# A change to a kernel

A Trainium2 kernel in Tile for eight cores. Each change is traced through the code before it is run; then its result is given, and at the end why.

## The inputs

From the reference program:

~~~python
kernel_name = 'mk_prb_d2_jaxref_r8_509bee'
~~~

The reference program's inputs, by name, type and shape, before any split over the cores:

~~~text
L0_attn_encodings: bfloat16 [32, 256, 128]
L0_attn_attn_W: bfloat16 [128, 384]
L0_attn_attn_b: bfloat16 [384]
L0_attn_out_W: bfloat16 [128, 128]
L0_attn_out_b: bfloat16 [128]
L0_ffn_Wg: bfloat16 [8, 128]
L0_ffn_W1: bfloat16 [8, 512, 128]
L0_ffn_b1: bfloat16 [8, 512]
L0_ffn_W2: bfloat16 [8, 128, 512]
L0_ffn_b2: bfloat16 [8, 128]
L1_attn_W_qkv: bfloat16 [384, 128]
L1_ffn_shared_up: bfloat16 [512, 128]
L1_ffn_shared_gate: bfloat16 [512, 128]
L1_ffn_shared_down: bfloat16 [128, 512]
L1_ffn_routed_up: bfloat16 [7, 512, 128]
L1_ffn_routed_gate: bfloat16 [7, 512, 128]
L1_ffn_routed_down: bfloat16 [7, 128, 512]
L1_ffn_router_w: bfloat16 [7, 128]
~~~

## The kernel

This version passes the check below. Parts that the changes do not touch are left out, as marked.

~~~python
import concourse.bass as bass
import concourse.tile as tile
from concourse import mybir
from concourse.kernels.custom_comms.mesh import tile_mesh_allgather_device
F32 = mybir.dt.float32
BF = mybir.dt.bfloat16
HF = mybir.dt.float16
I32 = mybir.dt.int32
ALU = mybir.AluOpType
AF = mybir.ActivationFunctionType
AX = mybir.AxisListType
ET = mybir.EngineType
GROUP = [list(range(8))]
def input_shard_spec():
    return {"L0_attn_encodings": (("core_a", "core_b", "hbm"), None, None)}
def kernel(tc, ins, outs):
    nc = tc.nc
    out = outs[0]
    PE, ACT, DVE, POOL, SP = nc.tensor, nc.scalar, nc.vector, nc.gpsimd, nc.sync
    with tc.tile_pool(name="cst", bufs=1) as cst, \
         tc.tile_pool(name="wk", bufs=1) as wk, \
         tc.tile_pool(name="rot", bufs=3) as rot, \
         tc.tile_pool(name="drm", bufs=1, space=bass.MemoryType.DRAM) as drm, \
         tc.tile_pool(name="psA", bufs=2, space=bass.MemoryType.PSUM) as psA, \
         tc.tile_pool(name="psB", bufs=2, space=bass.MemoryType.PSUM) as psB, \
         tc.tile_pool(name="psC", bufs=2, space=bass.MemoryType.PSUM) as psC, \
         tc.manual_schedule(engines={ET.PE, ET.Activation, ET.DVE, ET.Pool}):
        def pm(shape, dt=F32, name="m"):
            return psB.tile(shape, dt, name=name, tag="m")
        def pl(shape, dt=F32, name="s"):
            return psA.tile(shape, dt, name=name, tag="s", bufs=2, offset=0)
        def pa(shape, dt=F32, name="acc"):
            return psC.tile(shape, dt, name=name, tag="acc")
        def sb(shape, dt, name, tag=""):
            return cst.tile(shape, dt, name=name, tag=tag or name)
# ... lines 36 to 80 left out
        def warm(n):
            if not wps:
                wps.append(pa([128, 512], name="wp"))
            wp = wps[0]
            for _ in range(n):
                PE.matmul(wp[:], wz[:, 0:128], wz[:], start=True, stop=True)
# ... lines 87 to 108 left out
        for j in range(4):
            POOL.memset(om[:, j, 8 * j:8 * j + 8], 1.0)
        Pts = [sb([128, 2, 384], BF, f"Pt{i}") for i in range(6)]
        ident = sb([128, 128], BF, "ident")
        utri = sb([128, 128], HF, "utri")
# ... lines 114 to 118 left out
        def consts2():
            POOL.tensor_copy(ident[:], idf[:])
            POOL.memset(utri[:], 1.0)
            POOL.affine_select(out=utri[:], in_=utri[:], compare_op=ALU.is_gt, fill=0.0, base=0,
                               pattern=[[1, 128]], channel_multiplier=-1)
            POOL.iota(iotas[:], pattern=[[1, 64], [0, 8]], base=1000, channel_multiplier=0,
# ... lines 125 to 133 left out
        def vcopy(o, i):
            DVE.tensor_copy(o, i)
        def acopy(o, i):
            ACT.activation(o, i, AF.Copy)
        def ln_stats(src, cs, tag):
            n = len(cs)
            st = wk.tile([128, n, 6], F32, name=tag + "st")
            mv = wk.tile([128, n, 2], F32, name=tag + "mv")
            for i, c in enumerate(cs):
                DVE.bn_stats(out=st[:, i, :], in_=src[:, c, :])
            for i in range(n):
                DVE.bn_aggr(out=mv[:, i, :], in_=st[:, i, :])
            return mv
        def ln_apply(src, dst, cs, mv, rstd):
            for i, c in enumerate(cs):
                DVE.tensor_scalar(dst[:, c, :], src[:, c, :], mv[:, i, 0:1], rstd[:, i:i + 1],
                                  ALU.subtract, ALU.mult)
        class Route:
            def __init__(self, n, ne, tag, eps, gp):
                self.n, self.ne, self.tag, self.eps, self.gp = n, ne, tag, eps, gp
                self.mask = self.t([128, n, 8], "mask", HF)
                if ne < 8:
                    POOL.memset(self.mask[:], 0.0)
            def t(self, shape, name, dt=F32):
                return wk.tile(shape, dt, name=self.tag + name)
            def bc(self, a):
                return a.unsqueeze(2).to_broadcast([128, self.n, self.ne])
# ... lines 161 to 174 left out
            def scaled(self, rstd):
                self.dr = self.t([128, self.n, self.ne], "dr")
                DVE.tensor_tensor(self.dr[:], self.d[:], self.bc(rstd), ALU.mult)
            def rank(self):
                n = self.n
                mflat = self.mask[:].rearrange("p c e -> p (c e)")
                self.rp = pm([128, 2, n * 8], name="rp")
                PE.matmul(self.rp[:, 0, :], utri[:], mflat, start=True, stop=True)
                PE.matmul(self.rp[:, 1, :], onesq[:], mflat, start=True, stop=True)
            def slots(self):
                n, gp = self.n, self.gp
                mx = self.mx = chk[:, 4:12] if self.ne == 8 else self.t([128, 8], "mx")[:]
                return [
                    lambda: DVE.scalar_tensor_tensor(gp[:, :, 8:16], self.mask[:], 1000.0,
                                                     self.rp[:, 0, :].rearrange("p (c e) -> p c e", e=8),
                                                     ALU.mult, ALU.add),
                    lambda: DVE.reduce_max(mx, self.rp[:, 1, :].rearrange("p (c e) -> p e c", e=8), axis=AX.X),
                ]
            def spill(self):
                n, gp, mx = self.n, self.gp, self.mx
                top = self.t([128, 1], "top")
                hs = self.hs = self.t([128, 8], "hs")
                hb = hs[:].unsqueeze(1).to_broadcast([128, n, 8])
                v, p7 = self.t([128, n, 8], "v"), self.t([128, n], "p7")
                return [
                    lambda: DVE.tensor_tensor(mx, mx, etie[:], ALU.subtract),
                    lambda: DVE.reduce_max(top[:], mx, axis=AX.X),
                    lambda: DVE.tensor_scalar(hs[:], mx, top[:], None, ALU.is_ge),
                    lambda: DVE.tensor_tensor(v[:], gp[:, :, 8:16], hb, ALU.mult),
                    lambda: DVE.reduce_sum(p7[:], v[:], axis=AX.X),
                    lambda: DVE.tensor_scalar_add(gp[:, :, 15], p7[:], -64.0),
                ]
            def spill_index(self):
                ei, es = self.t([128, 8], "ei"), self.t([128, 1], "es")
                ex = self.ex = self.t([128, 1], "ex", I32)
                return [
                    lambda: DVE.tensor_tensor(ei[:], self.hs[:], etie[:], ALU.mult),
                    lambda: DVE.reduce_sum(es[:], ei[:], axis=AX.X),
                    lambda: DVE.tensor_scalar_mul(ex[:], es[:], 64.0),
                ]
            def expw(self):
                self.E = self.t([128, self.n, self.ne], "E")
                ACT.activation(self.E[:], self.dr[:], AF.Exp)
            def weights(self):
                n, ne, gp = self.n, self.ne, self.gp
# ... lines 220 to 243 left out
        class Dispatch:
            def __init__(self, gp, xn, xgT, PwT, name):
                self.gp, self.xn, self.xgT, self.PwT = gp, xn, xgT, PwT
                self.P, self.g, self.tp = {}, {}, {}
                self.gpT = sb([32, 4, 128], HF, name)
                self.rows_d = drm.tile([2, 32, 2, 128], HF, name=name + "d")
                self.rep = sb([128, 2, 16, 256], HF, name + "r", "reps")
            def build(self, c):
                P = rot.tile([128, 64, 8], HF, name="P", bufs=3)
                self.P[c] = P
                pb = self.gp[:, c, 8:16].unsqueeze(1).to_broadcast([128, 64, 8])
                DVE.tensor_tensor(P[:], iotas[:], pb, ALU.is_equal)
            def gather(self, c, bank=None):
                gp = bank or pm([128, 512], name="gp")
                self.g[c] = gp
                PE.matmul(gp[:], self.xn[:, c, :], self.P[c][:].rearrange("p s e -> p (s e)"), start=True, stop=True)
            def evac(self, c, eng):
                eng(self.xgT[:, :, c * 64:(c + 1) * 64], self.g[c][:].rearrange("p (s e) -> p e s", e=8))
            def rows(self, h):
                tp = pm([32, 2, 128], HF, name="tpg")
                for i in range(2):
                    b = 2 * h + i
                    PE.transpose(tp[:, i, :], self.gp[:, 2 * b:2 * b + 2, :].rearrange("p c v -> p (c v)"), idh[:])
                self.tp[h] = tp
            def rows_out(self, h):
                DVE.tensor_copy(self.gpT[:, 2 * h:2 * h + 2, :], self.tp[h][:])
            def rows_dma(self, h):
                SP.dma_start(out=self.rows_d[h], in_=self.gpT[:, 2 * h:2 * h + 2, :])
                for r in range(2):
                    src = self.rows_d[h, 16 * r:16 * r + 16].rearrange("v b t -> v (b t)")
                    SP.dma_start(out=self.rep[64 * r:64 * r + 64, h], in_=src.unsqueeze(0).to_broadcast([64, 16, 256]))
            def scatter(self, e, h, eng):
                out = self.PwT[:, e, 2 * h:2 * h + 2, :].rearrange("k b t -> k (b t)")
                if eng is DVE:
                    DVE.scalar_tensor_tensor(out, self.rep[:, h, 8 + e, :], scol[:], self.rep[:, h, e, :],
                                             ALU.is_equal, ALU.mult)
                else:
                    hot = rot.tile([128, 256], HF, name="hot", bufs=1)
                    POOL.tensor_scalar(hot[:], self.rep[:, h, 8 + e, :], scol[:], None, ALU.is_equal)
                    POOL.tensor_tensor(out, hot[:], self.rep[:, h, e, :], ALU.mult)
            def combine(self, o, b, e, y, bo, stop):
                for r in range(2):
                    PE.matmul(o[r][:, bo, :], self.PwT[64 * r:64 * r + 64, e, b, :], y[64 * r:64 * r + 64, :],
                              start=False, stop=stop, skip_group_check=True)
        tasks = {}
        def task(eng, name, dur, fn, deps=(), alloc=(), free=(), at=0.0):
            assert name not in tasks, name
            tasks[name] = dict(eng=eng, dur=dur, fn=fn, deps=list(deps), alloc=list(alloc), free=list(free), at=at,
                               idx=len(tasks), bias=0.0)
        def chain(name, ops, n, deps=(), alloc=(), free=()):
            box = []
            def first():
                box.extend(ops())
                assert len(box) == n
                box[0]()
            for i in range(n):
                task("DVE", name if i == n - 1 else f"{name}.{i}", 0.13, first if i == 0 else (lambda i=i: box[i]()),
                     deps if i == 0 else [f"{name}.{i - 1}"], alloc if i == 0 else (), free if i == n - 1 else ())
        def lat(a, b):
            return 0.2 if a["eng"] != b["eng"] else 0.12 if a["eng"] == "DVE" else 0.0
# ... lines 304 to 348 left out
                        need[a] = need.get(a, 0) + 1
                    for a, k in need.items():
                        f = sorted(freed[a])
                        if len(f) < k:
                            ok = False
                            break
                        st = max(st, f[k - 1])
                    if not ok:
                        continue
                    st = max(st, eng_t.get(e, 0.0))
                    key = (max(st, eng_t.get(e, 0.0) + 0.1), -rank[n] - t["bias"], t["idx"])
                    if e not in best or key < best[e][0]:
                        best[e] = (key, st, n)
                assert best, ("stuck", ready)
                _, st, n = min(best.values(), key=lambda b: b[1])
                t = tasks[n]
                for a in t["alloc"]:
                    freed[a].remove(min(freed[a]))
                if t["eng"] == "PE" and 0.5 < st < 36.0 and not started:
                    started = n == "base0"
                    pad = 2 if n == "lg0" else 0
                    warm(0 if started else pad + int((st - eng_t.get("PE", 0.6)) / (0.43 if st < 4.5 else 0.22)))
                fin = st + t["dur"]
                end[n] = fin
                eng_t[t["eng"]] = fin
                for a in t["free"]:
                    freed[a].append(fin + 0.2)
                ready.remove(n)
                del left[n]
                for u in t["users"]:
                    missing[u] -= 1
                    if missing[u] == 0:
                        ready.append(u)
                t["fn"]()
        xn = sb([128, 8, 128], HF, "xn")
        xT = sb([128, 4, 128, 2], HF, "xT")
        xTf = xT[:].rearrange("d b p r -> d (b p r)")
        xsTv = xsT[:, 0, :].rearrange("d (b p r) -> d b p r", p=128, r=2)
        wq = sb([128, 3, 128], BF, "wq")
        qT = sb([128, 1024], HF, "qT", "qT")
        km = [sb([128, 1024], HF, f"km{j}") for j in range(4)]
        bcol = sb([128, 2], F32, "bcol")
        bvb = sb([128, 1], BF, "bvb")
        abp = sb([1, 2, 128], BF, "abp")
        rs0 = sb([128, 8], F32, "rs0")
        wgh = sb([128, 2, 8], HF, "wgh")
        rwT = sb([128, 8], F32, "rwT")
        b1T = sb([128, 32], F32, "b1T")
        wvT = sb([128, 128], BF, "wvT")
        A1 = sb([128, 128], BF, "A1")
        crow = sb([1, 4, 128], BF, "crow")
        aT = sb([128, 4, 128, 2], HF, "aT")
        aTf = aT[:].rearrange("d b p r -> d (b p r)")
        chk = sb([128, 32], F32, "chk")
        POOL.memset(chk[:], 0.0)
        awr = aw[:].rearrange("k (h t d) -> k t h d", t=3, d=8)
        T = {}
        def cast_w(t):
            POOL.tensor_copy(wq[:, t, :].rearrange("k (h d) -> k h d", d=8), awr[:, t, :, :])
        def cast_b():
            for i, t in enumerate((0, 2)):
                POOL.tensor_copy(abp[:, i, :].rearrange("o (h d) -> o h d", d=8),
                                 ab[:].rearrange("o (h t d) -> o t h d", t=3, d=8)[:, t, :, :])
        def bias_cols():
            T["bp"] = pm([128, 512], name="bp")
            for i in range(2):
                PE.matmul(T["bp"][:, i:i + 1], abp[:, i, :], ones[:, 0:1], start=True, stop=True)
        def bias_out():
            DVE.tensor_copy(bcol[:, 0:2], T["bp"][:, 0:2])
            DVE.tensor_copy(bvb[:], T["bp"][:, 1:2])
        def stats0(b):
            T["mv", b] = ln_stats(x_sb, (2 * b, 2 * b + 1), f"l0{b}")
        def rstd0(b):
            lnv = wk.tile([128, 2], F32, name=f"l0lv{b}")
            ACT.activation(lnv[:], T["mv", b][:, :, 1], AF.Ln, bias=epsc[:])
            ACT.activation(rs0[:, 2 * b:2 * b + 2], lnv[:], AF.Exp, scale=-0.5)
        def apply0(b):
            ln_apply(x_sb, xn, (2 * b, 2 * b + 1), T["mv", b], rs0[:, 2 * b:2 * b + 2])
        def xT0(b):
            T["xT", b] = pm([128, 2, 128], HF, name="tp")
            for i in range(2):
                PE.transpose(T["xT", b][:, i, :], xn[:, 2 * b + i, :], idh[:])
        def xT0o(b, evac):
            evac(xT[:, b, :, :].rearrange("d p r -> d r p"), T["xT", b][:])
        def qk0(b):
            sl = slice(b * 256, (b + 1) * 256)
            T["qk", b] = pm([128, 2, 256], name="qk")
            PE.matmul(T["qk", b][:, 0, :], wq[:, 1, :], xTf[:, sl], start=True, stop=True)
            PE.matmul(T["qk", b][:, 1, :], wq[:, 0, :], xTf[:, sl], start=True, stop=True)
        def q0o(b):
            sl = slice(b * 256, (b + 1) * 256)
            if b == 0:
                ACT.activation(qT[:, sl], T["qk", b][:, 1, :], AF.Identity, bias=bcol[:, 0:1])
            else:
                DVE.tensor_scalar_add(qT[:, sl], T["qk", b][:, 1, :], bcol[:, 0:1])
        def km0o(b, js):
            sl = slice(b * 256, (b + 1) * 256)
            for j in js:
                DVE.tensor_scalar_mul(km[j][:, sl], T["qk", b][:, 0, :], mk[:, j:j + 1])
        def km0s(b):
            sl = slice(b * 256, (b + 1) * 256)
            for j in range(4):
                DVE.tensor_scalar_mul(km[j][:, sl], T["kT", b][:], mk[:, j:j + 1])
        def k0o(b):
            T["kT", b] = rot.tile([128, 256], HF, name="kT", bufs=1)
            vcopy(T["kT", b][:], T["qk", b][:, 0, :])
        def v0(b):
            vp = T["v", b] = pm([128, 2, 128], name="vp")
            for i in range(2):
                c = b * 2 + i
                PE.matmul(vp[:, i, :], xTf[:, c * 128:(c + 1) * 128], wq[:, 2, :], start=True, stop=True)
        def v0o(b):
            vv = T["v", b][:].rearrange("p c (i j d) -> p c i j d", j=4, d=8)
            for j in range(4):
                DVE.tensor_copy(vm[:, j, b * 2:b * 2 + 2, :, 8 * j:8 * j + 8], vv[:, :, :, j, :])
        units = [(b, j, g2) for b in range(4) for j in range(4) for g2 in range(2)]
        ops = {}
        def qk(u):
            b, j, g2 = units[u]
            q0 = b * 256
            S = T["S", u] = pl([128, 2, 512], name="S")
            for gi in range(2):
                rs = slice(32 * (g2 * 2 + gi), 32 * (g2 * 2 + gi) + 32)
                PE.matmul(S[:, gi, 0:128], km[j][rs, q0 + 128:q0 + 256], qT[rs, q0 + 128:q0 + 256],
                          start=True, stop=True)
            for gi in range(2):
                rs = slice(32 * (g2 * 2 + gi), 32 * (g2 * 2 + gi) + 32)
                PE.matmul(S[:, gi, 128:384], km[j][rs, q0:q0 + 128], qT[rs, q0:q0 + 256],
                          start=True, stop=True)
        def expS(u):
            ACT.activation(Pts[u % 6][:], T["S", u][:, :, 0:384], AF.Exp, scale=8.0 ** -0.5)
        def mask(u):
            dg = Pts[u % 6][:, :, 0:256].rearrange("p g (b k) -> p g b k", k=128)
            POOL.affine_select(out=dg, in_=dg, compare_op=ALU.is_ge, fill=0.0, base=0,
                               pattern=[[0, 2], [0, 2], [1, 128]], channel_multiplier=-1)
        def pv(t):
            b, j, _ = units[2 * t]
            if b not in ops:
                ops[b] = pa([128, 2, 256], name="op")
            op = ops[b]
            for blk in range(2):
                for w in range(2):
                    for i in range(4):
                        Pt = Pts[(2 * t + i // 2) % 6][:, i % 2, :]
                        lhsT = vm[:, j, 2 * b + blk, i, :] if w == 0 else om[:, j, :]
                        o = op[32 * i:32 * i + 32, w, 0:256] if blk == 0 else op[32 * i:32 * i + 32, w, 128:256]
                        PE.matmul(o, lhsT, Pt[:, 128:384] if blk == 0 else Pt[:, 0:128],
                                  start=(j == 0 and blk == 0 and w == 0), stop=(j == 3 and blk == 1),
                                  skip_group_check=True, tile_position=(0, 32 * i))
        def att_rec(b):
            lnd = rot.tile([128, 256], F32, name="lnd", bufs=2)
            ACT.activation(lnd[:], ops[b][:, 1, :], AF.Ln)
            rec = rot.tile([128, 256], F32, name="rec", bufs=2)
            ACT.activation(rec[:], lnd[:], AF.Exp, scale=-1.0)
            T["rec", b] = lnd, rec
        def att_out(b):
            lnd, rec = T["rec", b]
            DVE.tensor_tensor(aTf[:, b * 256:(b + 1) * 256], ops[b][:, 0, :], rec[:], ALU.mult)
            junk = rot.tile([128, 256], BF, name="junk", bufs=1)
            DVE.tensor_tensor_reduce(junk[:], lnd[:], lnd[:], 1.0 / 25.0, 0.0, ALU.mult, ALU.max, chk[:, b:b + 1])
        def centred(w, n, name):
            sm = wk.tile([n, 1], F32, name=name + "sm")
            DVE.reduce_sum(sm[:], w[:], axis=AX.X)
            DVE.tensor_scalar_mul(sm[:], sm[:], -1.0 / 128.0)
            T[name] = wk.tile([n, 128], F32, name=name + "wc")
            DVE.tensor_scalar_add(T[name][:], w[:], sm[:])
        def centredT(n, name):
            T[name + "T"] = pm([128, 8], name="tw")
            PE.transpose(T[name + "T"][:, 0:n], T[name][:], idf[0:n, 0:n])
        def wg_out():
            DVE.tensor_copy(wgh[:, 0, :], T["wgT"][:])
            DVE.tensor_tensor(wgh[:, 1, :], T["wgT"][:], wgh[:, 0, :], ALU.subtract)
        gp0 = sb([128, 8, 16], HF, "gp0")
        r0 = Route(8, 8, "r0", None, gp0)
        d0 = Dispatch(gp0, xn, sb([128, 8, 512], HF, "xg0"), sb([128, 8, 4, 128], HF, "PwT0", "PwT"), "gpT0")
        def logits0():
            T["lp"] = pm([128, 8, 8], name="lp")
            for c in range(8):
                for w in range(2):
                    PE.matmul(T["lp"][:, c, :], xsTv[:, c // 2, :, c % 2], wgh[:, w, :], start=(w == 0), stop=(w == 1))
        def tr_b1():
            T["b1"] = pm([128, 32], BF, name="tw")
            PE.transpose(T["b1"][:], b1n[:], ident[0:32, 0:32])
        def mm_crow():
            T["cr"] = pm([1, 128], name="cr")
            PE.matmul(T["cr"][:], bvb[:], ow[:], start=True, stop=True)
        def crow_out():
            DVE.tensor_tensor(crow[:], T["cr"][:].unsqueeze(1).to_broadcast([1, 4, 128]),
                              ob[:].unsqueeze(1).to_broadcast([1, 4, 128]), ALU.add)
        def tr_wv():
            T["wv"] = pm([128, 128], BF, name="tw")
            PE.transpose(T["wv"][:], wqkv1[:, 2, :], ident[:])
        def mm_A1():
            T["A1"] = pm([128, 128], name="ap_")
            PE.matmul(T["A1"][:], wqkv1[:, 0, :], wqkv1[:, 1, :], start=True, stop=True)
        for n, t in dict(x0=2.2, x1=2.6, aw=2.8, ab=3.0, x2=3.2, x3=3.2, wg=3.6, late=6.0, xst=8.0, w1=10.0, w2=14.0, qkv1=15.0,
                         l1w=30.0).items():
            task("LOAD" + n, n, 0.0, lambda: None, at=t)
        for i, t in enumerate((1, 0, 2)):
            task("POOL", f"wq{t}", 0.25, lambda t=t: cast_w(t), ["aw"])
        task("POOL", "abp", 0.2, cast_b, ["ab"])
        task("POOL", "consts2", 2.5, consts2, ["wq2", "abp"])
        task("PE", "bias", 0.1, bias_cols, ["abp"], ["m"])
        task("DVE", "biaso", 0.14, bias_out, ["bias"], free=["m"])
        task("DVE", "mk", 0.07, lambda: DVE.tensor_tensor(mk[:], mkb[:, 0, :], mkb[:, 1, :], ALU.add))
        for b in range(4):
            task("DVE", f"stats{b}", 0.56, lambda b=b: stats0(b), [f"x{b}"])
            task("ACT", f"rstd{b}", 0.3, lambda b=b: rstd0(b), [f"stats{b}"])
            task("DVE", f"apply{b}", 0.45, lambda b=b: apply0(b), [f"rstd{b}"])
            task("PE", f"xT{b}", 0.2, lambda b=b: xT0(b), [f"apply{b}"], ["m"])
            task("ACT" if b == 0 else "DVE", f"xTo{b}", 0.33, lambda b=b: xT0o(b, acopy if b == 0 else vcopy),
                 [f"xT{b}"], free=["m"])
            task("PE", f"qk{b}", 0.35, lambda b=b: qk0(b), [f"xTo{b}", "wq0", "wq1"], ["m"])
            task("ACT" if b == 0 else "DVE", f"qo{b}", 0.38, lambda b=b: q0o(b), [f"qk{b}", "biaso"])
            if b == 0:
                for j in range(4):
                    task("DVE", f"km{b}{j}", 0.39, lambda b=b, j=j: km0o(b, (j,)), [f"qk{b}", "mk"] + ([f"qo{b}"] + [
                        f"km{b}{i}" for i in range(3)] if j == 3 else []), free=["m"] if j == 3 else [])
            else:
                task("DVE", f"ko{b}", 0.33, lambda b=b: k0o(b), [f"qk{b}", f"qo{b}"] + ([f"km{b - 1}0"] if b > 1 else []),
                     free=["m"])
                task("DVE", f"km{b}0", 0.76, lambda b=b: km0s(b), [f"ko{b}", "mk"])
            task("PE", f"v{b}", 0.2, lambda b=b: v0(b), [f"xTo{b}", "wq2"], ["m"])
            task("DVE", f"vo{b}", 0.52, lambda b=b: v0o(b), [f"v{b}"], free=["m"])
        for u in range(32):
            b, j, _ = units[u]
            t = u // 2
            task("PE", f"S{u}", 0.32, lambda u=u: qk(u), [f"km{b}{j}" if b == 0 else f"km{b}0", f"qo{b}"], ["s"])
            task("ACT", f"exp{u}", 0.69, lambda u=u: expS(u), [f"S{u}"] + ([f"pv{(u - 6) // 2}"] if u >= 6 else []) +
                 ([f"exp{u - 1}"] if u else []), free=["s"])
            task("POOL", f"mask{u}", 0.58, lambda u=u: mask(u), [f"exp{u}", "consts2"])
            if u % 2 == 1:
                task("PE", f"pv{t}", 0.55, lambda t=t: pv(t), [f"mask{u - 1}", f"mask{u}", f"vo{b}"] +
                     ([f"pv{t - 1}"] if t else []), ["op"] if t % 4 == 0 else [])
        for b in range(4):
            task("ACT", f"rec{b}", 0.57, lambda b=b: att_rec(b), [f"pv{4 * b + 3}"] + ([f"aTo{b - 2}"] if b > 1 else []))
            task("DVE", f"aTo{b}", 0.7, lambda b=b: att_out(b), [f"rec{b}"], free=["op"])
        task("DVE", "wgc", 0.45, lambda: centred(wg, 8, "wg"), ["wg"])
        task("PE", "wgt", 0.1, lambda: centredT(8, "wg"), ["wgc"], ["m"])
        task("DVE", "wgo", 0.15, wg_out, ["wgt"], free=["m"])
        task("PE", "lg0", 0.7, logits0, ["xst", "wgo"], ["m"])
        chain("choose0", lambda: r0.choose(T["lp"]), 6, ["lg0"], free=["m"])
        task("DVE", "dr0", 0.14, lambda: r0.scaled(rs0[:]), ["choose0"] + [f"rstd{b}" for b in range(4)])
        task("ACT", "expw0", 0.17, r0.expw, ["dr0"])
        task("PE", "rank0", 0.15, r0.rank, ["choose0"], ["m"])
        chain("slots0", r0.slots, 2, ["rank0"], free=["m"])
        chain("weights0", r0.weights, 4, ["expw0"])
        for h in range(2):
            task("PE", f"rows0{h}", 0.2, lambda h=h: d0.rows(h), ["slots0", "weights0"], ["m"])
            task("DVE", f"rowso0{h}", 0.2, lambda h=h: d0.rows_out(h), [f"rows0{h}"], free=["m"])
            task("SP", f"rep0{h}", 6.0, lambda h=h: d0.rows_dma(h), [f"rowso0{h}"] + (["l1w"] if h == 0 else []))
        for c in range(8):
            task("DVE", f"P{c}", 0.34, lambda c=c: d0.build(c), ["slots0", "consts2"], ["P"])
            task("PE", f"g{c}", 0.3, lambda c=c: d0.gather(c), [f"P{c}", f"apply{c // 2}"], ["m"], free=["P"])
            task("DVE", f"go{c}", 0.6, lambda c=c: d0.evac(c, vcopy), [f"g{c}"], free=["m"])
        task("PE", "b1t", 0.1, tr_b1, ["late", "consts2"], ["m"])
        task("DVE", "b1o", 0.1, lambda: vcopy(b1T[:], T["b1"][:]), ["b1t"], free=["m"])
        task("PE", "crow", 0.15, mm_crow, ["exp31", "biaso"], ["m"])
        task("DVE", "crowo", 0.6, crow_out, ["crow"], free=["m"])
        task("PE", "wv", 0.1, tr_wv, ["qkv1", "consts2", "exp31"], ["m"])
        task("DVE", "wvo", 0.2, lambda: vcopy(wvT[:], T["wv"][:]), ["wv"], free=["m"])
# ... lines 610 to 614 left out
        NF = 2
# ... lines 616 to 620 left out
        def get_bank():
            if ("bk", 0) not in T:
                for i in range(4):
                    T["bk", i] = psA.tile([128, 512], F32, name=f"bk{i}", tag=f"bk{i}", bufs=1, offset=2048 * i)
                    banks.append(T["bk", i])
            return banks.pop(0)
        def h0(i, t):
            e, b0, nb = items[i]
            n = nb * 128
            if t == 0:
                T["hT", i] = rot.tile([128, 4, 512], HF, name="hT", bufs=4)
            m = 4 // nb
            hp = T["hp", i, t] = get_bank()
            for k in range(m):
                hc = t * m + k
                PE.matmul(hp[:, k * n:k * n + n], w1t[:, 0, e * 512 + hc * 128:e * 512 + hc * 128 + 128],
                          xg0[:, e, b0 * 128:b0 * 128 + n], start=True, stop=True)
        def gelu0(i, t):
            e, b0, nb = items[i]
            n, m = nb * 128, 4 // nb
            for k in range(m):
                hc = t * m + k
                ACT.activation(T["hT", i][:, hc, 0:n], T["hp", i, t][:, k * n:k * n + n], AF.Gelu,
                               bias=b1T[:, e * 4 + hc:e * 4 + hc + 1])
            banks.append(T["hp", i, t])
        def y0(i):
            e, b0, nb = items[i]
            yp = T["yp", i] = pm([128, nb, 128], name="yp")
            for b in range(nb):
                for hc in range(4):
                    PE.matmul(yp[:, b, :], T["hT", i][:, hc, b * 128:(b + 1) * 128], w2t[:, hc, e * 128:(e + 1) * 128],
                              start=(hc == 0), stop=(hc == 3))
        def y0o(i):
            e, b0, nb = items[i]
            if e not in ys:
                ys[e] = sb([128, 4, 128], HF, f"ys0_{e}", f"ys{e}")
            vcopy(ys[e][:, b0:b0 + nb, :], T["yp", i][:])
# ... lines 658 to 670 left out
        def comb0(i):
            e, b0, nb = items[i]
            for b in range(b0, b0 + nb):
                d0.combine(o0, b, e, ys[e][:, b, :], b, e == 7)
# ... lines 675 to 721 left out
        def x1_add(h):
            bs = slice(2 * h, 2 * h + 2)
            for r in range(2):
                DVE.tensor_tensor(x1v[:, bs, r, :], o0[r][:, bs, :], xsv[:, bs, r, :], ALU.add)
        def tpf(h):
            t = T["tpf", h] = pm([128, 4, 128], name="tpf")
            for i in range(4):
                PE.transpose(t[:, i, :], x1[:, 4 * h + i, :], idf[:])
        def x1To(h):
            T["x1T", h] = rot.tile([128, 4, 128], F32, name="x1T", bufs=1)
            (acopy if h else vcopy)(T["x1T", h][:], T["tpf", h][:])
        def stats1(h):
            mv = T["mv1", h] = ln_stats(x1, range(4 * h, 4 * h + 4), f"l1{h}")
            ve = T["ve", h] = wk.tile([128, 4], F32, name=f"l1ve{h}")
            DVE.tensor_scalar_add(ve[:], mv[:, :, 1], 1e-5)
        def rstd1(h):
            T["rs1", h] = wk.tile([128, 4], F32, name=f"l1rs{h}")
            POOL.tensor_tensor(T["rs1", h][:], T["ve", h][:], nhalf[:], ALU.pow)
        def nbias1(h):
            T["nb1", h] = wk.tile([128, 4], F32, name=f"l1nb{h}")
            DVE.scalar_tensor_tensor(T["nb1", h][:], T["mv1", h][:, :, 0], -1.0, T["rs1", h][:], ALU.mult, ALU.mult)
        def apply1(h):
            for i in range(4):
                ACT.activation(xm[:, 4 * h + i, :], x1[:, 4 * h + i, :], AF.Identity, bias=T["nb1", h][:, i:i + 1],
                               scale=T["rs1", h][:, i:i + 1])
        def logits1(h):
            lp = T["lp1", h] = pm([128, 4, 8], name="lp1")
            for i in range(4):
                PE.matmul(lp[:, i, 0:7], T["x1T", h][:, i, :], rwT[:, 0:7], start=True, stop=True)
        def xmT(h):
            tp = T["xmT", h] = pm([128, 512], HF, name="tp")
            for i in range(4):
                PE.transpose(tp[:, i * 128:(i + 1) * 128], xm[:, 4 * h + i, :], idh[:])
        def q1(h):
            qp = T["q1", h] = pm([128, 512], name="qp1")
            PE.matmul(qp[:], A1[:], xT1[:, h * 512:(h + 1) * 512], start=True, stop=True)
        def q1_out(h):
            o = qT1[:, h * 512:(h + 1) * 512]
            if h:
                ACT.activation(o, T["q1", h][:], AF.Copy, scale=128.0 ** -0.5)
            else:
                DVE.tensor_scalar_mul(o, T["q1", h][:], 128.0 ** -0.5)
        def vv1(h):
            vp = T["v1", h] = pm([128, 4, 128], name="vp1")
            for i in range(4):
                c = 4 * h + i
                PE.matmul(vp[:, i, :], xT1[:, c * 128:(c + 1) * 128], wvT[:], start=True, stop=True)
        def s1(b):
            S = T["S1", b] = (pm if b < 2 else pa)([128, 2, 256], name="S1")
            for qb in range(2):
                PE.matmul(S[:, qb, :], qT1[:, b * 256 + qb * 128: b * 256 + qb * 128 + 128],
                          xT1[:, b * 256:(b + 1) * 256], start=True, stop=True)
        def s1m(b):
            nm = T["nm", b] = rot.tile([128, 2], F32, name="nm")
            DVE.tensor_reduce(nm[:], T["S1", b][:], op=ALU.max, axis=AX.X, negate=True)
        def e1(b):
            Pf = rot.tile([128, 2, 256], BF, name="Pf", bufs=2)
            sm = rot.tile([128, 2], F32, name="sm")
            for qb in range(2):
                ACT.activation(Pf[:, qb, :], T["S1", b][:, qb, :], AF.Exp, bias=T["nm", b][:, qb:qb + 1],
                               accum_out=sm[:, qb:qb + 1])
            T["Pf", b] = Pf, sm
        def p1(b):
            Pf, sm = T["Pf", b]
            rc = rot.tile([128, 2], F32, name="rc")
            DVE.reciprocal(rc[:], sm[:])
            T["rc", b] = rc
        def p1s(b):
            for qb in range(2):
                o = T["Pf", b][0][:, qb, :]
                if b < 2:
                    ACT.activation(o, o, AF.Copy, scale=T["rc", b][:, qb:qb + 1])
                else:
                    DVE.tensor_scalar_mul(o, o, T["rc", b][:, qb:qb + 1])
        def pT1(b):
            tp = T["pT1", b] = pm([128, 2, 2, 128], BF, name="tps")
            for qb in range(2):
                for kb in range(2):
                    PE.transpose(tp[:, kb, qb, :], T["Pf", b][0][:, qb, kb * 128:(kb + 1) * 128], ident[:])
        def spill_dma(h):
            gx = rot.tile([128, 512], BF, name="gx", bufs=2)
            ux = rot.tile([128, 512], BF, name="ux", bufs=2)
            dx = rot.tile([128, 4, 128], BF, name="dx", bufs=2)
            ereg = SP.value_load(rts[h].ex[0:1, 0:1], min_val=0, max_val=6)
            SP.dma_start(out=gx[:], in_=gt[:, 0, bass.ds(ereg * 512, 512)])
            SP.dma_start(out=ux[:], in_=ut[:, 0, bass.ds(ereg * 512, 512)])
            SP.dma_start(out=dx[:], in_=dt_[:, :, bass.ds(ereg * 128, 128)])
            T["spill", h] = gx, ux, dx
        def set_(k, f):
            T[k] = f()
        sgs.extend(sb([128, 256], BF, f"sg{i}") for i in range(5))
        def hp1(key, g_, u_, rhs, k):
            hp = T["hp1", key] = get_bank()
            for t, w in ((0, g_), (1, u_)):
                PE.matmul(hp[:, t * 256:t * 256 + 256], w[:, k * 128:k * 128 + 128], rhs, start=True, stop=True)
        def silu(key):
            T["sg", key] = sgs.pop(0)
            ACT.activation(T["sg", key][:], T["hp1", key][:, 0:256], AF.Silu)
        def gate(key, dst, k):
            DVE.tensor_tensor(dst[:, k, :], T["sg", key][:], T["hp1", key][:, 256:512], ALU.mult)
            banks.append(T["hp1", key])
            sgs.append(T["sg", key])
        def he1(h, e, k):
            if k == 0:
                T["hT1", h, e] = rot.tile([128, 4, 256], BF, name="hT1", tag="hT", bufs=4)
            g_, u_ = (gt[:, 0, e * 512:(e + 1) * 512], ut[:, 0, e * 512:(e + 1) * 512]) if e < 7 else T["spill", h][:2]
            hp1((h, e, k), g_, u_, d1.xgT[:, e, h * 256:h * 256 + 256], k)
        def y1(h, e):
            if e % 2 == 0:
                T["yp1", h, e // 2] = pm([128, 2, 2, 128], name="yp1")
            yp = T["yp1", h, e // 2]
            for bi in range(2):
                for hc in range(4):
                    PE.matmul(yp[:, e % 2, bi, :], T["hT1", h, e][:, hc, bi * 128:(bi + 1) * 128],
                              dt_[:, hc, e * 128:(e + 1) * 128] if e < 7 else T["spill", h][2][:, hc, :],
                              start=(hc == 0), stop=(hc == 3))
        def he1b(e, kp, bi):
            if (kp, bi) == (0, 0):
                T["hT1", 1, e] = rot.tile([128, 4, 256], BF, name="hT1", tag="hT", bufs=4)
            g_, u_ = (gt[:, 0, e * 512:(e + 1) * 512], ut[:, 0, e * 512:(e + 1) * 512]) if e < 7 else T["spill", 1][:2]
            hp = T["hp1", (e, kp, bi)] = get_bank()
            x = d1.xgT[:, e, 256 + bi * 128:384 + bi * 128]
            for t, w in ((0, g_), (1, u_)):
                for i in range(2):
                    k = 2 * kp + i
                    PE.matmul(hp[:, t * 256 + i * 128:t * 256 + i * 128 + 128], w[:, k * 128:k * 128 + 128], x,
                              start=True, stop=True)
        def gateb(e, kp, bi):
            key = (e, kp, bi)
            DVE.tensor_tensor(T["hT1", 1, e][:, 2 * kp:2 * kp + 2, bi * 128:bi * 128 + 128],
                              T["sg", key][:].rearrange("p (i t) -> p i t", i=2),
                              T["hp1", key][:, 256:512].rearrange("p (i t) -> p i t", i=2), ALU.mult)
            banks.append(T["hp1", key])
            sgs.append(T["sg", key])
        def y1b(e, bi):
            if e % 2 == 0:
                T["yp1b", bi] = pm([128, 2, 128], name="yp1b")
            for hc in range(4):
                PE.matmul(T["yp1b", bi][:, e % 2, :], T["hT1", 1, e][:, hc, bi * 128:(bi + 1) * 128],
                          dt_[:, hc, e * 128:(e + 1) * 128] if e < 7 else T["spill", 1][2][:, hc, :],
                          start=(hc == 0), stop=(hc == 3))
        def y1ob(p, bi):
            if bi == 0:
                T["Y1", 1, p] = sb([128, 2, 2, 128], BF, f"ys1_{p}_1", f"ys{p + 4}")
            acopy(T["Y1", 1, p][:, :, bi, :], T["yp1b", bi][:])
        def y1o(h, p):
            T["Y1", h, p] = sb([128, 2, 2, 128], BF, f"ys1_{p}_{h}", f"ys{p + 4 * h}")
            acopy(T["Y1", h, p][:], T["yp1", h, p][:])
        def o1_base(h):
            T["o1", h] = [pa([128, 2, 128], name="o1") for r in range(2)]
            for r in range(2):
                o = T["o1", h][r]
                first = True
                for bi in range(2):
                    b = h * 2 + bi
                    for kb in range(2):
                        PE.matmul(o[:, bi, :], pT[:, b, kb, r, :], v1[:, 2 * b + kb, :], start=first, stop=False,
                                  skip_group_check=True)
                        first = False
                    for hc in range(4):
                        PE.matmul(o[:, bi, :], hs[b][:, hc, r * 128:(r + 1) * 128],
                                  dt_[:, hc, 896:1024], start=False, stop=False, skip_group_check=True)
        def comb1(b, p):
            h, bi = b // 2, b % 2
            for i in range(2):
                d1.combine(T["o1", h], b, 2 * p + i, T["Y1", h, p][:, i, bi, :], bi, p == 3)
        def finish1(b):
            for r in range(2):
                DVE.tensor_tensor(mine[:, 2 * b + r, :], T["o1", b // 2][r][:, b % 2, :], x1[:, 2 * b + r, :], ALU.add)
        def send1(b):
            tile_mesh_allgather_device(tc, every[:, b], mine[:, 2 * b:2 * b + 2, :].rearrange("p c d -> p (c d)"),
                                       "R p f -> S p R f", replica_groups=GROUP)
            SP.dma_start(out=ov[:, :, b, :], in_=every[:, b])
        def slow_init():
            T["slow"] = sb([128, 8, 128], BF, "slow", "xn")
            POOL.memset(T["slow"][:], 0.0)
        bad = sb([128, 1], HF, "bad")
        fcol = sb([128, 1], I32, "fcol")
        regs = {}
        ENG = {"PE": (ET.PE, PE), "ACT": (ET.Activation, ACT), "DVE": (ET.DVE, DVE), "POOL": (ET.Pool, POOL)}
        def check_ops(h):
            r = rts[h]
            ms = r.t([128, 1], "ms")
            return [
                lambda: DVE.tensor_reduce(ms[:], r.mask[:], op=ALU.add, axis=AX.XY),
                lambda: DVE.tensor_scalar(chk[:, 28 + h:29 + h], ms[:], 8.0, 100.0, ALU.not_equal, ALU.mult),
                lambda: DVE.scalar_tensor_tensor(chk[:, 12 + 8 * h:20 + 8 * h], r.hs[:], -200.0, r.mx, ALU.mult, ALU.add),
            ]
        def check0():
            ms = r0.t([128, 1], "ms")
            return [
                lambda: DVE.tensor_reduce(ms[:], r0.mask[:], op=ALU.add, axis=AX.XY),
                lambda: DVE.tensor_scalar(chk[:, 30:31], ms[:], 16.0, 100.0, ALU.not_equal, ALU.mult),
            ]
        def bad_ops():
            top = wk.tile([128, 1], F32, name="chktop")
            return [
                lambda: DVE.reduce_max(top[:], chk[:], axis=AX.X),
                lambda: DVE.tensor_scalar(bad[:], top[:], 64.0, None, ALU.is_gt),
            ]
        def bad_sum():
            T["bad"] = pm([128, 8], name="bads")
            PE.matmul(T["bad"][:, 0:1], onesq[:], bad[:], start=True, stop=True)
        def bad_out():
            DVE.tensor_scalar(fcol[:], T["bad"][:, 0:1], 0.0, None, ALU.is_gt)
        def bad_load():
            T["flag"] = nc.values_load(fcol[0:1, 0:1], min_val=0, max_val=1)
        def slow_batch(b, p1, p2, t):
            x_, acc, xnT, att, v, sg = (t[k][:, 0:256] for k in ("x", "acc", "xnT", "att", "v", "sg"))
            S, PT, hid = t["big"][:, 0:512], t["big"][:, 512:1024], t["big"][:, 1024:2048]
            w1f, uf, w2f = t["w1f"][:], t["uf"][:], t["w2f"][:]
            def by(a, n):
                return a.rearrange("p (r d) -> p r d", d=n)
            def layernorm(src):
                mv, rs, ve = t["mv"], t["rs"], t["ve"]
                for r in range(2):
                    DVE.bn_stats(out=t["st"][:, r, :], in_=by(src, 128)[:, r, :])
                    DVE.bn_aggr(out=mv[:, r, :], in_=t["st"][:, r, :])
                DVE.tensor_scalar_add(ve[:], mv[:, :, 1], 1e-5)
                POOL.tensor_tensor(rs[:], ve[:], nhalf[:, 0:2], ALU.pow)
                for r in range(2):
                    DVE.tensor_scalar(by(v, 128)[:, r, :], by(src, 128)[:, r, :], mv[:, r, 0:1], rs[:, r:r + 1],
                                      ALU.subtract, ALU.mult)
                    PE.transpose(p1[:, r * 128:r * 128 + 128], by(v, 128)[:, r, :], idf[:])
                DVE.tensor_copy(xnT.rearrange("d (p r) -> d r p", r=2), by(p1[:, 0:256], 128))
            def parity(a, r):
                return a.rearrange("d (p r) -> d r p", r=2)[:, r, :]
            def softmax(scale, causal):
                ACT.activation(S, p2[:], AF.Copy, scale=scale)
                if causal:
                    POOL.affine_select(out=by(S, 256), in_=by(S, 256), compare_op=ALU.is_ge, fill=-10000.0, base=0,
                                       pattern=[[1, 2], [-1, 256]], channel_multiplier=2)
                DVE.tensor_reduce(t["nm"][:], by(S, 256), op=ALU.max, axis=AX.X, negate=True)
                for r in range(2):
                    ACT.activation(by(S, 256)[:, r, :], by(S, 256)[:, r, :], AF.Exp, bias=t["nm"][:, r:r + 1],
                                   accum_out=t["sm"][:, r:r + 1])
                DVE.reciprocal(t["sm"][:], t["sm"][:])
                DVE.tensor_tensor(by(S, 256), by(S, 256), t["sm"][:].unsqueeze(2).to_broadcast([128, 2, 256]), ALU.mult)
                for kb in range(2):
                    for r in range(2):
                        PE.transpose(p1[:, kb * 256 + r * 128:kb * 256 + r * 128 + 128],
                                     by(S, 256)[:, r, kb * 128:kb * 128 + 128], idf[:])
                DVE.tensor_copy(PT, p1[:])
            def weighted(w, o):
                n = o.shape[-1] // 2
                for r in range(2):
                    for kb in range(2):
                        PE.matmul(o[:, r * n:r * n + n], PT[:, kb * 256 + r * 128:kb * 256 + r * 128 + 128], w(kb),
                                  start=(kb == 0), stop=(kb == 1))
            def gates(w, n, eps):
                L, d, a, f1, f2 = (t["g" + k] for k in "LdafF")
                m = t["gm"]
                def bc(z):
                    return z.unsqueeze(2).to_broadcast([128, 2, 8])
                w8 = t["w8"][:].unsqueeze(1).to_broadcast([128, 2, 8])
                DVE.memset(L[:], -1e30)
                for r in range(2):
                    PE.matmul(p2[:, r * 8:r * 8 + n], parity(xnT, r), w, start=True, stop=True)
                DVE.tensor_copy(L[:, :, 0:n], by(p2[:, 0:16], 8)[:, :, 0:n])
                DVE.reduce_max(m[:], L[:], axis=AX.X)
                DVE.tensor_tensor(d[:], L[:], bc(m[:]), ALU.subtract)
                ACT.activation(L[:], d[:], AF.Exp)
                DVE.scalar_tensor_tensor(a[:], d[:], 0.0, w8, ALU.is_ge, ALU.mult)
                DVE.reduce_max(m[:], a[:], axis=AX.X)
                DVE.tensor_tensor(f1[:], a[:], bc(m[:]), ALU.is_ge)
                DVE.scalar_tensor_tensor(d[:], f1[:], -1e35, d[:], ALU.mult, ALU.add)
                DVE.reduce_max(m[:], d[:], axis=AX.X)
                DVE.tensor_tensor(a[:], d[:], bc(m[:]), ALU.is_ge)
                DVE.tensor_tensor(a[:], a[:], w8, ALU.mult)
                DVE.reduce_max(m[:], a[:], axis=AX.X)
                DVE.tensor_tensor(f2[:], a[:], bc(m[:]), ALU.is_ge)
                DVE.tensor_tensor(f1[:], f1[:], f2[:], ALU.add)
                DVE.tensor_tensor(d[:], f1[:], L[:], ALU.mult)
                DVE.reduce_sum(m[:], d[:], axis=AX.X)
                if eps:
                    DVE.reduce_sum(t["gs"][:], L[:], axis=AX.X)
                    DVE.scalar_tensor_tensor(m[:], t["gs"][:], eps, m[:], ALU.mult, ALU.add)
                DVE.reciprocal(m[:], m[:])
                DVE.tensor_tensor(t["gg"][:], d[:], bc(m[:]), ALU.mult)
            def down(e):
                DVE.tensor_copy(t["gc"][:], t["gg"][:, :, bass.ds(e, 1)].rearrange("p r o -> p (r o)"))
                for r in range(2):
                    for hc in range(4):
                        PE.matmul(p2[:, r * 128:r * 128 + 128], parity(hid[:, hc * 256:hc * 256 + 256], r),
                                  w2f[:, hc * 128:hc * 128 + 128], start=(hc == 0), stop=(hc == 3))
                for r in range(2):
                    DVE.scalar_tensor_tensor(by(acc, 128)[:, r, :], p2[:, r * 128:r * 128 + 128], t["gc"][:, r:r + 1],
                                             by(acc, 128)[:, r, :], ALU.mult, ALU.add)
            DVE.tensor_copy(by(x_, 128), x_sb[:, bass.ds(b * 2, 2), :])
            layernorm(x_)
            DVE.memset(sg[0:1, :], 1.0)
            ACT.preload_act_table_set("exp_and_others")
            with tc.For_i(0, 16) as h:
                DVE.tensor_copy(t["wh"][:], wq[:, :, bass.ds(h * 8, 8)])
                DVE.tensor_copy(t["bh"][:], abp[:, 0, bass.ds(h * 8, 8)])
                PE.matmul(p1[0:8, 0:256], t["wh"][:, 0, :], xnT, start=True, stop=False)
                PE.matmul(p1[0:8, 0:256], t["bh"][:], sg[0:1, :], start=False, stop=True)
                PE.matmul(p1[0:8, 256:512], t["wh"][:, 1, :], xnT, start=True, stop=True)
                for kb in range(2):
                    PE.matmul(p2[:, kb * 8:kb * 8 + 8], xnT[:, kb * 128:kb * 128 + 128], t["wh"][:, 2, :],
                              start=True, stop=True)
                DVE.tensor_copy(uf[0:8, :], p1[0:8, :])
                DVE.tensor_copy(v[:, 0:16], p2[:, 0:16])
                for r in range(2):
                    PE.matmul(p2[:, r * 256:r * 256 + 256], parity(uf[0:8, 0:256], r), uf[0:8, 256:512], start=True, stop=True)
                softmax(8.0 ** -0.5, True)
                weighted(lambda kb: v[:, kb * 8:kb * 8 + 8], p2[:, 0:16])
                DVE.tensor_copy(by(att, 128)[:, :, bass.ds(h * 8, 8)], by(p2[:, 0:16], 8))
            gates(t["wg"][:], 8, None)
            for r in range(2):
                PE.transpose(p1[:, r * 128:r * 128 + 128], by(att, 128)[:, r, :], idf[:])
                PE.transpose(p2[0:8, r * 128:r * 128 + 128], t["gg"][:, r, :], idf[:])
            DVE.tensor_copy(v, p1[:, 0:256])
            DVE.tensor_copy(w1f[0:8, 0:256], p2[0:8, 0:256])
            DVE.tensor_copy(w2f[:, 0:128], ow[:])
            DVE.tensor_copy(w2f[0:8, 128:256], b2p[0:8, 0, :])
            for r in range(2):
                o = p2[:, r * 128:r * 128 + 128]
                PE.matmul(o, v[:, r * 128:r * 128 + 128], w2f[:, 0:128], start=True, stop=False)
                PE.matmul(o, w1f[0:8, r * 128:r * 128 + 128], w2f[0:8, 128:256], start=False, stop=False)
                PE.matmul(o, ones[:, 0:128], crow[:, 0, :], start=False, stop=True)
            DVE.tensor_tensor(acc, p2[:, 0:256], x_, ALU.add)
            ACT.preload_act_table_set("gelu_and_others")
            with tc.For_i(0, 8) as e:
                DVE.tensor_copy(w1f, w1t[:, 0, bass.ds(e * 512, 512)])
                DVE.tensor_copy(by(w2f, 128), w2t[:, :, bass.ds(e * 128, 128)])
                DVE.tensor_copy(t["b1"][:], b1T[:, bass.ds(e * 4, 4)])
                for hc in range(4):
                    PE.matmul(p1[:, 0:256], w1f[:, hc * 128:hc * 128 + 128], xnT, start=True, stop=True)
# ... lines 1051 to 1081 left out
        def slow_path():
# ... lines 1083 to 1089 left out
            for k, s in dict(mv=[2, 2], st=[2, 6], rs=[2], ve=[2], nm=[2], sm=[2], gL=[2, 8], gd=[2, 8], ga=[2, 8], gf=[2, 8],
                             gF=[2, 8], gm=[2], gs=[2], gg=[2, 8], gc=[2], wh=[3, 8], b1=[4], w8=[8], wg=[8]).items():
                t[k] = wk.tile([128] + s, F32, name="sl_" + k)
            t["bh"] = wk.tile([1, 8], F32, name="sl_bh")
# ... lines 1094 to 1099 left out
        def pick(b):
            DVE.copy_predicated(mine[:, 2 * b:2 * b + 2, :], fcol[:].unsqueeze(2).to_broadcast([128, 2, 128]),
                                T["slow"][:, 2 * b:2 * b + 2, :])
        def send_last():
            with tc.collective(replica_groups=GROUP, shared_outs=[every[:, 2], every[:, 3]], sems=2) as cc:
                for i, b in enumerate((2, 3)):
                    cc.remote_dma_broadcast_einops(every[:, b], mine[:, 2 * b:2 * b + 2, :].rearrange("p c d -> p (c d)"),
                                                   remote_sem=cc.sems[i], repeat="R p f -> S p R f")
                for i, b in enumerate((2, 3)):
                    cc.wait_inc(cc.sems[i], 16, acquire=[every[:, b]])
                    SP.dma_start(out=ov[:, :, b, :], in_=every[:, b])
        SCE, SCD = "POOL", 1.9
        first = [f"h{len(items) - 1}{t}" for t in range(2)]
        EB = 4
        EXPB = 3
# ... lines 1115 to 1163 left out
            def sg_deps(h, e):
                return ["ldsilu1" if h == 1 or e >= EXPB else "ldsilu0"]
# ... lines 1166 to 1227 left out
        chain("chkL0", check0, 2, ["choose0"])
        chain("bad", bad_ops, 2, ["chk0", "chk1", "chkL0"])
        task("PE", "bads", 0.1, bad_sum, ["bad"], ["m"])
        task("DVE", "bado", 0.1, bad_out, ["bads"], free=["m"])
        task("POOL", "slow0", 0.5, slow_init, [f"g{c}" for c in range(8)])
# ... lines 1233 to 1237 left out
        for n, t in tasks.items():
# ... lines 1239 to 1254 left out
            if n.split(".")[0] in CH1:
                t["bias"] = 22.0
            if n[:3] == "bad":
                t["bias"] = 0.0
            if n[:4] in ("hps2", "hps3") or n[:5] in ("sils2", "sils3", "muls2", "muls3") or n == "base11":
# ... lines 1260 to 1262 left out
~~~

## The check

Each version is built for the chip and then run in the instruction-level simulator with its race detector on. The run must end, and the outputs must be finite and agree with the reference within bounds. A version can fail by a data race, a semaphore race, a deadlock, NaN or inf, wrong values, a read of memory that it has not written, or a refusal by the build. The simulator fills memory that was never written with NaN and refuses most reads of bytes that still belong to an earlier tile. Tile gives a tile its slot at its first write; tiles of one tag take their slots in the order in which the code first writes them, while other ready work may be reordered; a deadlock over slots is found when the kernel is built.

## Change 1, to the kernel above

~~~diff
--- before.py
+++ after.py
@@ -476,7 +476,7 @@
                 PE.matmul(S[:, gi, 128:384], km[j][rs, q0:q0 + 128], qT[rs, q0:q0 + 256],
                           start=True, stop=True)
         def expS(u):
-            ACT.activation(Pts[u % 6][:], T["S", u][:, :, 0:384], AF.Exp, scale=8.0 ** -0.5)
+            ACT.activation(Pts[u % 6][:], T["S", u][:, :, 0:384], AF.Exp, scale=90.0)
         def mask(u):
             dg = Pts[u % 6][:, :, 0:256].rearrange("p g (b k) -> p g b k", k=128)
             POOL.affine_select(out=dg, in_=dg, compare_op=ALU.is_ge, fill=0.0, base=0,
~~~

### Trace

1. The diff has one hunk, in `expS(u)`. The scale immediate of the Exp activation goes from `8.0 ** -0.5` (0.354) to `90.0`. The operands stay `Pts[u % 6]` (BF, [128, 2, 384]) and `T["S", u]` (PSUM tag "s", 2 slots). No semaphore, pool tag, shape or index changes.

2. Legality and ordering. ScalarE computes func(scale * in + bias), and the scale is an fp32 immediate, so 90.0 is as legal as 0.354. At u=0 the activation reads S0 and writes Pts[0]. At u=6 it writes Pts[0] again, after `pv{(u - 6) // 2}` = pv0. At u=31 it writes Pts[1], after pv12, which is the reader of units 24 and 25. These are the same instructions over the same bytes, so the hunk adds no race and no deadlock over slots.

3. Does the fast path now give a wrong softmax? The numerator and denominator both come from `Pts`, through `vm` (w=0) and `om` (w=1) in `pv`. `att_out` multiplies `ops[b][:, 0, :]` by exp(-ln(den)). The result is a normalised softmax at a scale 254 times too large. Taken alone this is a wrong attention output in `aT`, so whether it reaches the output depends on the guard.

4. Which lines watch for that? `att_rec` puts ln(den) in `lnd`. `att_out` then runs `DVE.tensor_tensor_reduce(junk[:], lnd[:], lnd[:], 1.0 / 25.0, 0.0, ALU.mult, ALU.max, chk[:, b:b + 1])`. `bad_ops` takes the max of `chk` and tests `is_gt` 64. Since lnd²/25 > 64 means |lnd| > 40, a denominator above e^40 or below e^-40 raises `bad`. `bad_sum` spreads it over the partitions with `onesq`, `bad_out` makes `fcol`, and `bad_load` reads the flag.

5. Is the flag raised? The input values are not printed. As a trial, take LayerNormed rows of 128 and weights of standard deviation 0.02, so q and k entries are about 0.23. An 8-element dot product then has unit 0.051, and the scaled unit is 4.6. A row needs a dot product of about 8.7 units to pass 40, which is common among thousands of rows. With weights near 0.09 the scaled values are in the hundreds, and the limit is passed everywhere. Only much smaller weights would leave the flag down with a wrong attention.

6. Does the slow path avoid the changed scale? `slow_batch` starts from `x_sb`, computes its own layernorm, q, k and v from `wq` and `abp`, and calls `softmax(8.0 ** -0.5, True)` with a row max subtracted. It reads neither `Pts` nor `aT`. `pick(b)` copies `T["slow"]` over `mine` where `fcol` is set. `wq`, `abp`, `w1t`, `w2t` and `crow` hold weight-derived values that the changed scale does not reach. The body of `slow_path` and the task that orders it before the sends are left out, so that order is not claimed here.

7. Does Exp overflow on the way? BF16 and fp32 reach about e^88.7. The exponent is applied before `mask`, so about 3.1 million entries (32·128·768) count, masked ones included. With weights of 0.02 the largest dot product is near 20 units, or about 92 after scaling, which is close to the limit. With larger weights inf is certain. Inf in `Pts` meets zeros in `vm` and `om`, and inf times 0 is NaN. A NaN could also pass the `is_gt` test unflagged, and the Trainium skill does not say how max treats it. This question stays open, because it depends on input magnitudes that are not shown.

8. Underflow: early causal rows have few keys, so den may be e^-40 or less. Down to about e^-87, `rec` stays finite in F32 and the flag rises. A den of exactly 0 gives Ln of 0, and then 0 times inf. At the 0.02 trial scale that is unlikely.

9. Downstream in the finite case, `aT` is a convex mix of v rows, so HF holds it. `junk` at 70²/25 = 196 is fine in BF. Routing of layer 1 sees altered but finite values, and `mine` is overwritten by `pick`.

10. Weighing: the change drives the kernel onto its guarded fallback, which recomputes the layer at the right scale. The riskiest access is the enlarged exponent written to `Pts`, and the lines that close it are the `chk` reduction in `att_out` together with `copy_predicated` in `pick`. The main threat is inf or NaN from overflow (E), followed by wrong values if the flag stays down. The forecast is a narrow pass.

Verdict before the run: it passes the check (chance of passing: 56 in 100).

### Result

The version produced NaN or inf.

~~~text
concourse.bass_interp.WorkerFailure: Worker process crashed during simulation: 1 (exit code 1), 2 (exit code 1), 3 (exit code 1), 4 (exit code 1), 5 (exit code 1), 6 (exit code 1), 7 (exit code 1), 8 (exit code 1)
Worker 1 raised bass_rust.NonfiniteError: dt.float32@S_343_set:[[1024, 128], [512, 2], [1, 384]]_acted has 41692 nonfinite elements, 42.41129557291667%
(The other workers' errors are in this exception's `raised`, and on stderr.)
~~~

## Why change 1 failed

Another version passed the same check. Against the failing version:

~~~diff
--- before.py
+++ after.py
@@ -476,7 +476,7 @@
                 PE.matmul(S[:, gi, 128:384], km[j][rs, q0:q0 + 128], qT[rs, q0:q0 + 256],
                           start=True, stop=True)
         def expS(u):
-            ACT.activation(Pts[u % 6][:], T["S", u][:, :, 0:384], AF.Exp, scale=90.0)
+            ACT.activation(Pts[u % 6][:], T["S", u][:, :, 0:384], AF.Exp, scale=8.0 ** -0.5)
         def mask(u):
             dg = Pts[u % 6][:, :, 0:256].rearrange("p g (b k) -> p g b k", k=128)
             POOL.affine_select(out=dg, in_=dg, compare_op=ALU.is_ge, fill=0.0, base=0,
@@ -917,7 +917,7 @@
             top = wk.tile([128, 1], F32, name="chktop")
             return [
                 lambda: DVE.reduce_max(top[:], chk[:], axis=AX.X),
-                lambda: DVE.tensor_scalar(bad[:], top[:], 64.0, None, ALU.is_gt),
+                lambda: DVE.tensor_scalar(bad[:], top[:], 51.0, None, ALU.is_gt),
             ]
         def bad_sum():
             T["bad"] = pm([128, 8], name="bads")
~~~

The rule comes from the message: the simulator rejects nonfinite values in the activation's own fp32 result (`_acted`). The named pattern, 128 × 2 × 384 = 98,304 elements, fits `T["S", u][:, :, 0:384]`. 41,692 of them, 42.4 %, are nonfinite. The name `S` and the partition step of 1024 fit the [128, 2, 512] tile too, so the line is `ACT.activation(Pts[u % 6][:], T["S", u][:, :, 0:384], AF.Exp, scale=90.0)`. The message does not say which unit u.

`expS` subtracts no row maximum. In fp32, exp overflows above about 88.7, so every raw score above 88.7 / 90 ≈ 0.99 becomes inf. At `8.0 ** -0.5` the limit is a raw score of about 251. The new scale is about 255 times the old one. The run stops inside the Exp, before `mask`, `pv`, the `chk` reduction or `pick` can act on that unit.

The first hunk restores the scale and removes the overflow at its source, so it cures the fault. The second hunk only lowers the limit of the guard and touches nothing that this Exp reads or writes. That small scale is what protects the same line in the passing kernel.

If the inf ran on, `om` holds zeros beside its ones, and inf times 0 in `pv` would give NaN denominators. Whether the guard would then raise `bad` is not run. The printed lines of the fallback read neither `Pts` nor `aT`. What a chip would put out is not settled by the printed code or the message; the run shows only that the checker objects.

The trace in hindsight. Step 7 reached the cause and left it: "This question stays open, because it depends on input magnitudes". Step 10 then forecast a pass by trusting the guard. The message shows that the check also fails on inf in an activation's own result, so a later `chk` and `pick` cannot rescue an overflowing Exp.

Working backwards from the limit would have shown it. A raw score near 1 overflows, which in the passing kernel is a scaled score of only about 0.35. Weights of 0.02 were assumed without evidence. With them, the sum of eight products of standard deviation 0.051 has a deviation of about 0.145, or 13 after scaling; step 5's "scaled unit is 4.6" is that of one product, so its 8.7 units and step 7's 20 units are about 3 and 7 deviations of the sum. That puts overflow at the edge, whereas 42.4 % nonfinite means a far wider spread. Step 5's other case, weights near 0.09 with values in the hundreds, already overflows, but step 5 used it only to show that the flag rises.

Steps 5 and 7 also leave a pass by way of `lnd` at most a narrow band: some ln(den) must pass 40 in magnitude to raise the flag there while every exponent stays at least under about 88.7. Step 10 named both threats and still forecast a pass; its statement that the change drives the kernel onto the fallback is not borne out, since the run stops at the Exp. The bounds of step 7 recount correctly, and the 254 of step 3 is 254.6 before rounding.

To carry over. When a change raises the scale of an Exp that subtracts no maximum, divide 88.7 by the new scale and ask whether raw inputs reach that value. A fallback chosen later does not help where the check rejects inf in the intermediate result.
